# A change to a kernel

A Trainium2 kernel in raw Bass. Each change is traced through the code before it is run; then its result is given, and at the end why.

## The inputs

From the reference program:

~~~python
kernel_name = 'mk_xattn_seq_d4_seqx_r2_4c1af9'
~~~

The reference program's inputs, by name, type and shape:

~~~text
x: float32 [8, 512, 512]
ctx_2048: float32 [8, 512, 1024]
mask_S_fk1: float32 [512]
mask_S_fk0: float32 [512]
L0_xattn_Wq: float32 [512, 1024]
L0_xattn_Wk: float32 [1024, 1024]
L0_xattn_Wv: float32 [1024, 1024]
L0_xattn_Wo: float32 [1024, 512]
L0_xattn_bo: float32 [512]
L0_xattn_token_indices_A: int32 [2]
L0_xattn_token_indices_B: int32 [2]
L1_xattn_wq: float32 [512, 512]
L1_xattn_wk: float32 [1024, 128]
L1_xattn_wv: float32 [1024, 128]
L1_xattn_wo: float32 [512, 512]
L1_xattn_norm_w: float32 [512]
L2_xattn_wq: float32 [512, 512]
L2_xattn_wk: float32 [1024, 128]
L2_xattn_wv: float32 [1024, 128]
L2_xattn_wo: float32 [512, 512]
L2_xattn_norm_w: float32 [512]
L3_xattn_wq: float32 [512, 512]
L3_xattn_wk: float32 [1024, 128]
L3_xattn_wv: float32 [1024, 128]
L3_xattn_wo: float32 [512, 512]
L3_xattn_norm_w: float32 [512]
~~~

## The kernel

This version passes the check below. Parts that the changes do not touch are left out, as marked.

~~~python
from contextlib import ExitStack, contextmanager
import concourse.bass as bass
from concourse import mybir
P = 128
W = 512
F32 = mybir.dt.float32
F32R = mybir.dt.float32r
I32 = mybir.dt.int32
ALU = mybir.AluOpType
ACT = mybir.ActivationFunctionType
AX = mybir.AxisListType
B = 8
C = 512
CT = 1024
S = 512
INNER0 = 1024
INNER = 512
KV = 128
LAYERS = 3
PROJ = INNER0 + LAYERS * KV
KT = S // P
QT = S // P
CK = C // P
EPS = 1e-5
SUPPRESS = 20.0
DMA = 16
SHIFT = 96
BIAS = 64
def as_f32(ap):
    return ap.bitcast(F32)
def project_contexts(nc, ctx_t, wk, wv, k_scratch, v_scratch, first, bias, bias_rows):
    name = "cp"
    KC = CT // P
    NCH = KC // 2
    KB = PROJ // P
    VP = 3
    VB = KT * VP
    PAIRS = B // 2
    CHUNK_AT = {2 * j + 1: j for j in range(NCH)}
    FIRST_AT = {(0, 2 * i): i for i in range(len(first))}
    RAW = 3
    START = [("c", 0), ("w", 0), *(("c", j) for j in range(1, NCH)), *(("w", n) for n in range(1, 5))]
    EARLY = 5
    LAST_RAW = RAW - 1
    BANKS = 4
    V_BANK = 2 * KB % BANKS
    with ExitStack() as mem:
        def sb(n, shape, dt):
            return mem.enter_context(nc.sbuf_tensor(f"{name}_{n}", shape, dt))
        def sem(n):
            return mem.enter_context(nc.semaphore(f"{name}_{n}"))
# ... lines 52 to 57 left out
        PER = S // P
# ... lines 59 to 69 left out
        ps = mem.enter_context(nc.psum_tensor(f"{name}_ps", [P, BANKS, W], F32))
# ... lines 71 to 89 left out
        def columns(w, n):
            return w[:, :, n * P:(n + 1) * P]
        def pair(c, j):
            return c[:, 2 * j:2 * j + 2, :]
        def start_place(kind, i):
            at = START.index((kind, i))
            return at % RAW, at // RAW + 1
        def c_place(b, j):
            if isinstance(b, int) and b == 0:
                return start_place("c", j)
            return j % 2, len(START) // RAW + (b - 1) * (NCH // 2) + j // 2 + 1
        def w_place(n):
            if n < EARLY:
                return start_place("w", n)
            return LAST_RAW, len(START) // RAW + n - EARLY + 1
        def f_place(i):
            return LAST_RAW, len(START) // RAW + 2 * KB - EARLY + i + 1
        def v_bank(n):
            return (n + V_BANK) % BANKS
        def width(n):
            return W if n // KT < 2 else LAYERS * KV
        def pairs(eng, body):
            body(0, False)
            with eng.Fori(1, PAIRS - 1) as bb:
                body(bb, False)
            body(PAIRS - 1, True)
        def weights_behind(bb, par, n, last):
            if isinstance(bb, int) and bb == 0 and par == 0 and 0 <= n < KB - EARLY:
                return EARLY + n
            return KB + n if last and par == 1 and n >= 0 else None
        block = mem.enter_context(nc.Block())
        @block.gpsimd
        def _(pool):
            for credit in (*k_stored, *v_stored):
                pool.sem_inc(credit, 1)
            pool.iota(key_i[:, :], pattern=[[1, PER]], base=0, channel_multiplier=PER).then_inc(key_made, 1)
        @block.sync
        def _(sp):
            def load_w(n):
                slot, count = w_place(n)
                src = (wk if n < KB else wv).rearrange("(k p) n -> p k n", p=P)
                sp.dma_start(raw[slot].rearrange("p (k n) -> p k n", k=KC), columns(src, n % KB))                    .then_inc(raw_in[slot], DMA)
            def load_c(b, place, j):
                slot, count = c_place(place, j)
                src = ctx_t[b].rearrange("(k p) s -> p k s", p=P)
                sp.dma_start(raw[slot].rearrange("p (k s) -> p k s", k=2), pair(src, j)).then_inc(raw_in[slot], DMA)
            for at, (kind, i) in enumerate(START):
# ... lines 137 to 141 left out
                else:
                    load_w(i)
            def load_c_behind(b, place, j):
                sp.wait_ge(w_split, EARLY)
                sp.wait_ge(c_split, place * NCH + j - 1)
                load_c(b, place, j)
            def keys(bb, last):
# ... lines 149 to 194 left out
        def _(act):
            def round_w(n):
                slot, count = w_place(n)
                act.wait_ge(raw_in[slot], count * DMA)
                act.activation(columns(w_hi, n % KB), raw[slot].rearrange("p (k n) -> p k n", k=KC), ACT.Copy)                    .then_inc(w_rounded, 1)
            def round_c(place, par, j):
                slot, count = c_place(place, j)
                act.wait_ge(raw_in[slot], count * DMA)
                act.activation(pair(c_hi[par], j), raw[slot].rearrange("p (k s) -> p k s", k=2), ACT.Copy)                    .then_inc(c_rounded, 1)
            for kind, i in START:
                if kind == "c":
                    round_c(0, 0, i)
                else:
                    round_w(i)
            def keys(bb, last):
                for par in range(2):
                    b = bb * 2 + par
                    for n in range(KB):
                        m = par * KB + n
                        act.wait_ge(k_done, b * KB + n + 1)
                        act.wait_ge(k_stored[m % 2], 1 + bb * (DMA * KB) + DMA * (m // 2))
                        act.activation(out[m % 2][:, 0, :], ps[:, m % BANKS, :], ACT.Copy).then_inc(k_hi, 1)
                        w = weights_behind(bb, par, n - 1, last)
                        if w is not None:
                            round_w(w)
                        if n in CHUNK_AT:
                            round_c(b + 1, 1 - par, CHUNK_AT[n])
            def values(bb, last):
                for par in range(2):
                    b = bb * 2 + par
                    for n in range(VB):
                        w = width(n)
                        act.wait_ge(v_done, b * VB + n + 1)
                        act.wait_ge(v_stored[n % 2], 1 + bb * (DMA * VB) + DMA * ((par * VB + n) // 2))
                        act.activation(as_f32(out[n % 2][:, 0, 0:w]), ps[:, v_bank(n), 0:w], ACT.Copy).then_inc(v_taken, 1)
                        if n in CHUNK_AT and not (last and par == 1):
                            round_c(B + b + 1, 1 - par, CHUNK_AT[n])
                        if last and (par, n - 1) in FIRST_AT:
                            i = FIRST_AT[par, n - 1]
                            slot, count = f_place(i)
                            src, hi, lo = first[i]
                            act.wait_ge(raw_in[slot], count * DMA)
                            act.activation(hi, raw[slot].rearrange("p (k s) -> p k s", k=hi.shape[1]), ACT.Copy)                                .then_inc(f_rounded, 1)
            pairs(act, keys)
            round_w(2 * KB - 1)
            for i in range(2):
                act.wait_ge(k_stored[i], 1 + DMA * KB * PAIRS)
            pairs(act, values)
        @block.vector
        def _(dve):
            def rest_w(n):
                slot, count = w_place(n)
                dve.wait_ge(w_rounded, n + 1)
                dve.tensor_tensor(columns(w_lo, n % KB), raw[slot].rearrange("p (k n) -> p k n", k=KC),
                                  as_f32(columns(w_hi, n % KB)), ALU.subtract).then_inc(w_split, 1)
            def rest_c(place, par, j):
                slot, count = c_place(place, j)
                dve.wait_ge(c_rounded, place * NCH + j + 1)
                dve.tensor_tensor(pair(c_lo[par], j), raw[slot].rearrange("p (k s) -> p k s", k=2),
                                  as_f32(pair(c_hi[par], j)), ALU.subtract).then_inc(c_split, 1)
# ... lines 255 to 285 left out
            def make_bias():
# ... lines 287 to 289 left out
                def then(ins):
                    step[0] += 1
                    ins.then_inc(bias_step, 1)
                    dve.wait_ge(bias_step, step[0])
# ... lines 294 to 307 left out
                then(dve.tensor_scalar(hit[:, 1, :], hit[:, 2, :], -1.0, 1.0, ALU.mult, ALU.add))
                dve.tensor_tensor(ind[:, 0, :], hit[:, 0, :], hit[:, 1, :], ALU.mult).then_inc(bias_made, 1)
                dve.tensor_copy(ind[:, 1, :], hit[:, 2, :]).then_inc(bias_made, 1)
            pairs(dve, keys)
# ... lines 312 to 315 left out
        def _(pe):
            def behind(taken, at, distance):
                if not isinstance(at, int) or at >= distance:
                    pe.wait_ge(taken, at - distance + 1)
            def keys(bb, last):
                for par in range(2):
                    b = bb * 2 + par
                    for n in range(KB):
                        m = par * KB + n
                        behind(k_taken, b * KB + n, 2 if m < 2 else BANKS)
                        for k in range(KC):
                            if n == 0 and k % 2 == 0:
                                pe.wait_ge(c_split, b * NCH + k // 2 + 1)
                            if k == 0:
                                pe.wait_ge(w_split, n + 1)
                            for i, (w, c) in enumerate(((w_hi, c_hi), (w_hi, c_lo), (w_lo, c_hi))):
                                done = pe.matmul(ps[:, m % BANKS, :], w[:, k, n * P:(n + 1) * P], c[par][:, k, :],
                                                 start=(k == 0 and i == 0), stop=(k == KC - 1 and i == 2))
                        done.then_inc(k_done, 1)
            def values(bb, last):
                for par in range(2):
                    b = bb * 2 + par
                    for n in range(VB):
                        w, t, c0 = width(n), n % KT, n // KT * W
                        if isinstance(b, int) and b == 0 and n < BANKS:
                            pe.wait_ge(k_taken, B * KB - BANKS + n + 1)
                        else:
                            behind(v_taken, b * VB + n, BANKS)
                        if t == 0:
                            pe.wait_ge(w_split, KB + (c0 + w) // P)
                        for k in range(KC):
                            if n == 0 and k % 2 == 0:
                                pe.wait_ge(c_split, (B + b) * NCH + k // 2 + 1)
                            for i, (c, v) in enumerate(((c_hi, w_hi), (c_hi, w_lo), (c_lo, w_hi))):
                                done = pe.matmul(ps[:, v_bank(n), 0:w], c[par][:, k, t * P:(t + 1) * P],
                                                 v[:, k, c0:c0 + w],
                                                 start=(k == 0 and i == 0), stop=(k == KC - 1 and i == 2))
                        done.then_inc(v_done, 1)
            pairs(pe, keys)
            pairs(pe, values)
class Kind:
    def __init__(self, layers, inner, head, shared_kv):
        self.layers = layers
        self.d = head
        self.T = inner // P
        self.H = P // head
        self.shared = shared_kv
        self.PASS = 4 * head // P
        self.NS = self.H // 2 * KT
        self.M = self.H * QT
        self.KHEADS = 1 if shared_kv else self.H
        assert self.M == 2 * self.NS and self.T % RING == 0
RING = 4
AHEAD = 3
def attention_layers(nc, name, kind, x_in, x_out, k_scratch, v_scratch, wq, wo, shared, norm_w=None,
                     bias=None):
    L, d, T, H, NS, M, PASS = kind.layers, kind.d, kind.T, kind.H, kind.NS, kind.M, kind.PASS
    N = L * B
    has_norm = norm_w is not None
    scale = d ** -0.5
    UT = T // RING
    PRE = (KT - 1, KT - 1) if has_norm else (KT,)
    SUMS = sum(PRE) - len(PRE)
    WO_AT = (1, 3)
    PARTS = 4
    SPLIT_AT = T - AHEAD
    LEAD = M + (12 if has_norm else 2)
    PLACES = (10, 10, M, M, 12) if has_norm else (M,) * T + (0,)
    FIRST = [sum(PLACES[:t]) for t in range(T + 1)]
    PERIOD = T * M
    assert sum(PLACES) == PERIOD
    XT = CK if has_norm else CK // 2
    XC = CK // XT
    SQ = CK
    MS = 1 + PARTS
    EARLIER = 1 if has_norm else 0
    LOAD_AT = 2 if has_norm else T - 4
    RS = 4 if kind.shared else 1
    RES = 4 if kind.shared else 2
    UR = CK // RES
    with ExitStack() as mem:
        def sb(n, shape, dt):
            return mem.enter_context(nc.sbuf_tensor(f"{name}_{n}", shape, dt))
        def sem(n):
            return mem.enter_context(nc.semaphore(f"{name}_{n}"))
        wq_hi, wq_lo = (w[:, :, 0:T * P] for w in shared["wq"])
        wo_hi = sb("wo_hi", [P, T, C], F32R)
        wo_lo = sb("wo_lo", [P, T, C], F32R)
        x_hi, x_lo = shared["x"]
        x_raw = shared["x_raw"]
        x_res = sb("x_res", [P, RS, S], F32)
        qn_hi = sb("qn_hi", [P, S], F32R)
        qn_lo = sb("qn_lo", [P, S], F32R)
        a_hi = sb("a_hi", [P, T, S], F32R)
        a_lo = sb("a_lo", [P, T, S], F32R)
        q_ops = sb("q_ops", [P, RING, H, PASS, S], F32R)
        k_ops = sb("k_ops", [P, RING, kind.KHEADS, PASS, S], F32R)
        v = sb("v", [P, KT, P], F32)
        probs = sb("probs", [P, NS, 2, S], F32)
        sums = sb("sums", [P, H // 2, 2, S], F32)
        stage = sb("stage", [P, 2, S], F32)
        results = sb("results", [P, RES, S], F32) if has_norm else stage
        max_cols = sb("max_cols", [P, 2, P + QT], F32)
        ident = sb("ident", [P, P], F32)
        ones = sb("ones", [P, P if has_norm else d], F32)
        if has_norm:
            w_raw = sb("w_raw", [P, 1, 4 * W], F32)
            qf = sb("qf", [P, S], F32)
            inv = sb("inv", [P, S], F32)
            sq = sb("sq", [P, CK, S], F32)
            ms = sb("ms", [P, 2, S], F32)
            nw = sb("nw", [P, CK], F32)
        else:
            w_raw = x_raw[:, :, :].rearrange("p (a k) s -> p a (k s)", a=1)
            bo_cols = sb("bo_cols", [P, C // P], F32)
        ps = mem.enter_context(nc.psum_tensor(f"{name}_ps", [P, 8, W], F32))
        OUTB, DENB = 6, 3
        TURNB, QB = 2, 5
        if has_norm:
            MAXB = (4, 7, 5, 4, 7, 5, 4, 7, 4, 7) + (3 * (4, 7, 5) + (4,)) + (5 * (7, 4, 5) + (7,)) \
                + (5 * (4, 7, 5) + (4,)) + 4 * (7, 4, 5)
        else:
            MAXB = T * (4, 7, 5, 4, 7, 5, 4, 7)
        TAKEN_AT = {FIRST[t] + MAXB[FIRST[t]:].index(QB): t for t in range(T + 1) if PLACES[t]}
        SUMB = OUTB
        OB = (0, 1, 3, 2)
        consts = sem("consts")
        consts_v = sem("consts_v")
# ... lines 444 to 463 left out
        smax = sem("smax")
        reduced = sem("reduced")
        turned = sem("turned")
        shifted = sem("shifted")
        scored = sem("scored")
        exped = sem("exped")
        pv = sem("pv")
        summed = sem("summed")
        den_done = sem("den_done")
        den_taken = sem("den_taken")
        recip_done = sem("recip_done")
        normed = sem("normed")
        o_hi = sem("o_hi")
        o_lo = sem("o_lo")
        o_proj = sem("o_proj")
        res_in = [sem(f"res_in{i}") for i in range(RS)]
        added = sem("added")
        stored = [sem(f"stored{i}") for i in range(RES)]
        def bank(i):
            return ps[:, i, :]
        def q_bank(t, early):
            return bank((QB, TURNB, OUTB)[t] if early else QB)
        def max_bank(p):
            return MAXB[p % PERIOD]
        def last_use(b, p):
            return max(m for m in range(p - PERIOD, p) if max_bank(m) == b)
        def max_count(it, p):
            return it * PERIOD + LEAD + p + 1
        def max_place(it, p):
            u, n = divmod(LEAD + p, M)
            return it + u // T, u % T, n
        def k_head(h):
            return 0 if kind.shared else h
        def place(it, t):
            return (it + 1, t - T) if t >= T else (it, t)
        def ring_count(it, t):
            return it * UT + t // RING + 1
        WCH = 2 * T * P * CK // (4 * W)
        HALF = WCH // 2
        def chunk(w, c):
            src = w.rearrange("(k p) n -> p k n", p=P)
            n = src.shape[1] // HALF
            return src[:, (c % HALF) * n:(c % HALF + 1) * n, :]
        def raw_chunk(c, slot):
            n = (CK if c < HALF else T) // HALF
            return w_raw[:, slot, :].rearrange("p (k n) -> p k n", k=n), range((c % HALF) * n, (c % HALF + 1) * n)
# ... lines 510 to 512 left out
        def _(sp):
# ... lines 514 to 525 left out
            def load_q(it, t):
                s = t % RING
                sp.wait_ge(q_lo, it * T + t + 1)
                for h in range(H):
                    for i, part in enumerate((qn_lo, qn_hi, qn_hi)):
                        at = (i * d) % P
                        sp.dma_start(as_f32(q_ops[at:at + d, s, h, (i * d) // P, :]),
                                     as_f32(part[h * d:(h + 1) * d, :])).then_inc(q_in[s], DMA)
            def load_v(t, n=None):
                b, l = (0, 0) if n is None else (n % B, n // B)
                src = v_scratch[b].rearrange("k p n -> p k n")
                if kind.shared:
                    sp.dma_start(v[:, :, :], src[:, :, bass.ds(INNER0 + l * KV, KV)]).then_inc(v_in, DMA)
                else:
                    sp.dma_start(v[:, :, :], src[:, :, t * P:(t + 1) * P]).then_inc(v_in, DMA)
            def load_x(b):
                src = x_in[b].rearrange("(k p) s -> p k s", p=P)
                sp.dma_start(x_raw[:, :, :], src).then_inc(x_in_s, DMA)
# ... lines 544 to 549 left out
                def spread(row, n):
                    rows = bias["rows"][row:row + n]
                    return rows.rearrange("r (a s) -> r a s", a=1).broadcast_to((n, RING * H, S))
# ... lines 553 to 577 left out
            with sp.Fori(0, N) as it:
                nxt = (it + 1) % N
                for t in range(T):
                    sp.wait_ge(scored, 1 + (it * T + t) * NS)
                    it_q, t_q = place(it, t + AHEAD)
                    load_k(it_q, t_q, it if t + AHEAD < T else nxt)
                    if t == LOAD_AT:
                        def x_free():
                            sp.wait_ge(x_split, (it + 1 + EARLIER) * XC)
                            for i in range(RES):
                                sp.wait_ge(stored[i], 1 + it * (UR * DMA))
                        if has_norm:
                            x_free()
# ... lines 591 to 620 left out
                    if not kind.shared:
                        sp.wait_ge(pv, 1 + (it * T + t + 1) * KT)
                        load_v((t + 1) % T, it if t + 1 < T else nxt)
                    if t < T - 1:
                        load_q(it_q, t_q)
                if kind.shared:
                    sp.wait_ge(pv, 1 + (it + 1) * (T * KT))
                    load_v(0, nxt)
                load_q(it + 1, AHEAD - 1)
                for o in range(CK):
                    sp.wait_ge(added, CK + it * CK + o + 1)
                    sp.dma_start(x_out[it % B][o * P:(o + 1) * P, :], results[:, o % RES, :])\
                        .then_inc(stored[o % RES], DMA)
                    if o + RS < CK:
                        sp.dma_start(x_res[:, (o + RS) % RS, :],
                                     x_in[it % B][(o + RS) * P:(o + RS + 1) * P, :])\
                            .then_inc(res_in[(o + RS) % RS], DMA)
            for i in range(RES):
                sp.wait_ge(stored[i], 1 + N * UR * DMA)
            sp.wait_ge(x_in_s, (N + 1 + EARLIER) * DMA)
            if has_norm:
                sp.wait_ge(w_in[0], (2 * L + 2) * DMA)
                sp.wait_ge(nw_in, (L + 1) * DMA)
            for t in range(AHEAD):
                sp.wait_ge(k_in[t], ring_count(N, t) * (3 * DMA))
                sp.wait_ge(q_in[t], ring_count(N, t) * (3 * H * DMA))
            sp.wait_ge(v_in, (N + 1 if kind.shared else N * T + 1) * DMA)
        @block.gpsimd
        def _(pool):
            for credit in (scored, pv, normed, den_taken, *stored):
                pool.sem_inc(credit, 1)
            pool.sem_inc(added, CK)
            pool.sem_inc(x_in_s, DMA)
            pool.sem_inc(x_hi_done, XC)
            pool.sem_inc(x_split, XC)
            if has_norm:
                pool.sem_inc(sq_step, CK - 1)
            pool.memset(ident[:, :], 0.0).then_inc(consts, 1)
            pool.wait_ge(consts, 1)
            pool.affine_select(out=ident[:, :], in_=ident[:, :], compare_op=ALU.not_equal, fill=1.0, base=0,
                               pattern=[[-1, P]], channel_multiplier=1).then_inc(consts, 1)
            if not has_norm:
                pool.wait_ge(consts, 2)
                pool.memset(as_f32(k_ops[X0:SHIFT, :, :, PASS - 1, :]), 0.0).then_inc(consts, 1)
                pool.wait_ge(consts, 3)
                pool.memset(as_f32(k_ops[SHIFT:P, :, :, PASS - 1, :]), 1.0).then_inc(consts, 1)
            def sum_squares(n):
                for k in range(1, CK):
                    pool.wait_ge(sq_step, n * SQ + k)
                    pool.tensor_tensor(sq[:, 0, :], sq[:, 0, :], sq[:, k, :], ALU.add).then_inc(sq_step, 1)
            def sum_probs(it, t):
                for i in range(1, max(PRE)):
                    for hp in (hp for hp in range(H // 2) if i < PRE[hp]):
                        n = i * (H // 2) + hp
                        if i > 1:
                            pool.wait_ge(summed, (it * T + t) * SUMS + n - H + 1)
                        pool.wait_ge(exped, (it * T + t) * NS + n + 1)
                        pool.tensor_tensor(sums[:, hp], (probs if i == 1 else sums)[:, hp], probs[:, n], ALU.add)\
                            .then_inc(summed, 1)
            def rest_q(it, t):
                if has_norm:
                    pool.wait_ge(q_hi, it * T + t + 1)
                    pool.tensor_tensor(qn_lo[:, :], qf[:, :], as_f32(qn_hi[:, :]), ALU.subtract).then_inc(q_lo, 1)
            def rest_output(it, t):
                pool.wait_ge(o_hi, it * T + t + 1)
                pool.tensor_tensor(a_lo[:, t, :], stage[:, t % 2, :], as_f32(a_hi[:, t, :]), ALU.subtract)\
                    .then_inc(o_lo, 1)
            for t in range(AHEAD):
                rest_q(0, t)
            if has_norm:
                sum_squares(1)
            with pool.Fori(0, N) as it:
                for t in range(T):
                    sum_probs(it, t)
                    if t > 0:
                        rest_output(it, t - 1)
                    rest_q(*place(it, t + AHEAD))
                    if t == T - 1:
                        rest_output(it, t)
                    if has_norm and t == T - 1:
                        sum_squares(it + 2)
        @block.scalar
        def _(act):
            def round_chunk(c, slot, count, l=0):
                act.wait_ge(w_in[slot], count * DMA)
                raw, ks = raw_chunk(c, slot)
                if c < HALF and has_norm:
                    act.wait_ge(nw_in, (l + 1) * DMA)
                for i, k in enumerate(ks):
                    if c < HALF and has_norm:
                        ins = act.activation(wq_hi[:, k, :], raw[:, i, :], ACT.Copy, scale=nw[:, k:k + 1])
                    else:
                        ins = act.activation((wq_hi if c < HALF else wo_hi)[:, k, :], raw[:, i, :], ACT.Copy)
                ins.then_inc(w_rounded, 1)
            def round_x(n, c):
                act.wait_ge(x_in_s, (n + 1) * DMA)
                act.activation(x_hi[:, c * XT:(c + 1) * XT, :], x_raw[:, c * XT:(c + 1) * XT, :], ACT.Copy).then_inc(x_hi_done, 1)
            def squares(n):
                act.wait_ge(x_in_s, (n + 1) * DMA)
                act.activation(sq[:, :, :], x_raw[:, :, :], ACT.Square).then_inc(sq_step, 1)
            def inv_rms(n):
                act.wait_ge(ms_step, MS * (n + 1))
                act.activation(inv[:, :], ms[:, 1, :], ACT.Sqrt, scale=scale * scale).then_inc(inv_done, 1)
            def round_q(it, t, first=False, early=False):
                if has_norm:
                    act.wait_ge(q_taken, it * T + t + 1)
                else:
                    act.wait_ge(q_proj, it * T + t + 1)
                if not first:
                    it_p, t_p = (it, t - 1) if t > 0 else (it - 1, T - 1)
                    act.wait_ge(q_in[t_p % RING], ring_count(it_p, t_p) * (3 * H * DMA))
                if has_norm:
                    act.activation(qn_hi[:, :], qf[:, :], ACT.Copy).then_inc(q_hi, 1)
                else:
                    act.activation(qn_hi[:, :], q_bank(t, early), ACT.Copy, scale=scale).then_inc(q_hi, 1)
            def shift(it, t):
                act.wait_ge(turned, it * T + t + 1)
                for h in range(H):
                    ins = act.activation(q_ops[SHIFT:SHIFT + 1, t % RING, h, PASS - 1, :],
                                         ps[32 * h:32 * h + 1, TURNB, :], ACT.Copy)
                ins.then_inc(shifted, 1)
            def take_denominators(it, t):
                act.wait_ge(den_done, it * T + t + 1)
                if not has_norm and t < 2:
                    act.wait_ge(stored[t], 1 + it * (2 * DMA))
                if t >= 2:
                    act.wait_ge(o_lo, it * T + t - 1)
                act.activation(stage[:, t % 2, :], bank(DENB), ACT.Copy).then_inc(den_taken, 1)
            def round_output(it, t):
                act.wait_ge(normed, 1 + it * T + t + 1)
                act.activation(a_hi[:, t, :], stage[:, t % 2, :], ACT.Copy).then_inc(o_hi, 1)
            if has_norm:
                squares(0)
                round_chunk(0, 0, 1)
                inv_rms(0)
            for t in range(AHEAD):
                round_q(0, t, first=(t == 0), early=True)
            shift(0, 0)
            if has_norm:
                squares(1)
            with act.Fori(0, N) as it:
                for t in range(T):
                    for s in range(NS):
                        act.wait_ge(scored, 1 + (it * T + t) * NS + s + 1)
                        act.activation(probs[:, s], ps[:, 2 * (s % 2):2 * (s % 2) + 2, :], ACT.Exp)\
                            .then_inc(exped, 1)
                        if t == SPLIT_AT and s in ((3,) if has_norm else (0, 2)):
                            round_x(it + 1, 0 if has_norm else s // 2)
                        if has_norm and t == T - 1 and s == NS - 1:
                            squares(it + 2)
                        if has_norm and t == 1 and s == NS - 1:
                            act.wait_ge(q_taken, (it + 1) * T)
                            inv_rms(it + 1)
                        if has_norm and t > 0 and s == 1:
                            round_q(*place(it, t - 1 + AHEAD))
                        if t > 0 and s == NS // 2:
                            round_output(it, t - 1)
                        if not has_norm and t in WO_AT and s == NS // 2:
                            with act.If(it == 0):
                                round_chunk(HALF + WO_AT.index(t), 0, WO_AT.index(t) + 1)
                        if has_norm and t == 0 and s == NS // 2:
                            with act.If(it % B == 0):
                                round_chunk(1, 0, 2 * (it // B) + 2)
                        if has_norm and t == SPLIT_AT and s == NS // 2:
                            with act.If(it % B == B - 1):
                                round_chunk(0, 0, 2 * (it // B) + 3, it // B + 1)
                    if has_norm:
                        take_denominators(it, t)
                    shift(*place(it, t + 1))
                    if not has_norm:
                        take_denominators(it, t)
                        round_q(*place(it, t + AHEAD))
                    if has_norm and t == T - 1:
                        round_q(*place(it, t + AHEAD))
                    if t == T - 1:
                        round_output(it, t)
        @block.vector
        def _(dve):
            dve.memset(max_cols[:, :, :], 0.0).then_inc(consts_v, 1)
            dve.memset(ones[:, :], 1.0).then_inc(consts_v, 1)
            dve.memset(as_f32(q_ops[X0:P, :, :, PASS - 1, :]), 0.0).then_inc(consts_v, 1)
            if has_norm:
                dve.memset(as_f32(k_ops[SHIFT:P, :, :, PASS - 1, :]), 1.0).then_inc(consts_v, 1)
            def rest_chunk(c, slot, count):
                dve.wait_ge(w_rounded, count)
                raw, ks = raw_chunk(c, slot)
                hi, lo = (wq_hi, wq_lo) if c < HALF else (wo_hi, wo_lo)
                for i, k in enumerate(ks):
                    if c < HALF and has_norm:
                        ins = dve.scalar_tensor_tensor(out=lo[:, k, :], in0=raw[:, i, :], scalar=nw[:, k:k + 1],
                                                       in1=as_f32(hi[:, k, :]), op0=ALU.mult, op1=ALU.subtract)
                    else:
                        ins = dve.tensor_tensor(lo[:, k, :], raw[:, i, :], as_f32(hi[:, k, :]), ALU.subtract)
                ins.then_inc(w_split, 1)
            def mean_square(n):
                dve.wait_ge(ssum_done, n + 1)
                dve.tensor_scalar(ms[:, 0, :], bank(SUMB), 1.0 / C, EPS, ALU.mult, ALU.add).then_inc(ms_step, 1)
            def invert_mean_square(n, i):
                w = S // PARTS
                if i == 0:
                    dve.wait_ge(ms_step, MS * n + 1)
                dve.reciprocal(ms[:, 1, i * w:(i + 1) * w], ms[:, 0, i * w:(i + 1) * w]).then_inc(ms_step, 1)
            def take_q(it, t, first=False, early=False):
                if has_norm:
                    dve.wait_ge(q_proj, it * T + t + 1)
                    if not first:
                        dve.wait_ge(q_lo, it * T + t)
                    dve.wait_ge(inv_done, it + 1)
                    dve.tensor_tensor(qf[:, :], q_bank(t, early), inv[:, :], ALU.mult).then_inc(q_taken, 1)
                else:
                    dve.wait_ge(q_hi, it * T + t + 1)
                    dve.scalar_tensor_tensor(out=qn_lo[:, :], in0=q_bank(t, early), scalar=scale, in1=as_f32(qn_hi[:, :]),
                                             op0=ALU.mult, op1=ALU.subtract).then_inc(q_lo, 1)
            def reduce_max(it, p):
                it_m, t, n = max_place(it, p)
                dve.wait_ge(smax, max_count(it, p))
                col = n % QT + 32 * (n // QT)
                dve.tensor_reduce(max_cols[:, t % 2, col:col + 1], bank(max_bank(p)),
                                  AX.X, ALU.max, negate=True).then_inc(reduced, 1)
            def split_x(n, c):
                dve.wait_ge(x_hi_done, n * XC + c + 1)
                dve.tensor_tensor(x_lo[:, c * XT:(c + 1) * XT, :], x_raw[:, c * XT:(c + 1) * XT, :],
                                  as_f32(x_hi[:, c * XT:(c + 1) * XT, :]), ALU.subtract).then_inc(x_split, 1)
            def reciprocals(it, t, parts):
                n = S // PARTS
                for i in parts:
                    if i == 0:
                        dve.wait_ge(den_taken, 1 + it * T + t + 1)
                    den = stage[:, t % 2, :]
                    dve.reciprocal(stage[:, t % 2, i * n:(i + 1) * n], den[:, i * n:(i + 1) * n])\
                        .then_inc(recip_done, 1)
            def normalise(it, t):
                dve.wait_ge(recip_done, (it * T + t + 1) * PARTS)
                dve.tensor_tensor(stage[:, t % 2, :], bank(OUTB), stage[:, t % 2, :], ALU.mult).then_inc(normed, 1)
            if has_norm:
                rest_chunk(0, 0, 1)
# ... lines 857 to 863 left out
            def add_result(it, o):
                dve.wait_ge(o_proj, it * CK + o + 1)
                dve.wait_ge(res_in[o % RS], (it * (CK // RS) + o // RS + 1) * DMA)
                dve.wait_ge(stored[o % RES], 1 + it * (UR * DMA) + o // RES * DMA)
                if has_norm:
                    ins = dve.tensor_tensor(results[:, o % RES, :], bank(OB[o]), x_res[:, o % RS, :], ALU.add)
# ... lines 870 to 874 left out
            def grouped_tile(it, t):
                p, main = FIRST[t], (8, 10, M, M)[t]
                for i in range(main):
                    reduce_max(it, p + i)
                    if t > 0 and i == 0:
                        normalise(it, t - 1)
                    if t == 0 and i % 2 == 1:
                        invert_mean_square(it + 1, i // 2)
                    if t == 0 and i == 4:
                        with dve.If(it % B == 0):
                            rest_chunk(1, 0, 2 * (it // B) + 2)
                    if t == SPLIT_AT and i == 6:
                        with dve.If(it % B == B - 1):
                            rest_chunk(0, 0, 2 * (it // B) + 3)
                    if t == SPLIT_AT and i == main - 1:
                        split_x(it + 1, 0)
                reciprocals(it, t, range(2))
                if t == 0:
                    reduce_max(it, p + main)
                reciprocals(it, t, range(2, 3))
                if t == 0:
                    reduce_max(it, p + main + 1)
                take_q(*place(it, t + AHEAD))
                reciprocals(it, t, range(3, PARTS))
            def head_tile(it, t):
                p = FIRST[t]
                for i in range(M - 2):
                    reduce_max(it, p + i)
                    if t > 0 and i == 0:
                        normalise(it, t - 1)
                    if t in WO_AT and i == M // 2:
                        with dve.If(it == 0):
                            rest_chunk(HALF + WO_AT.index(t), 0, WO_AT.index(t) + 1)
                if t == SPLIT_AT:
                    for c in range(XC):
                        split_x(it + 1, c)
                reciprocals(it, t, range(2))
                reduce_max(it, p + M - 2)
                reciprocals(it, t, range(2, 3))
                reduce_max(it, p + M - 1)
                reciprocals(it, t, range(3, PARTS))
                take_q(*place(it, t + AHEAD))
            for p in range(-LEAD, 0):
                reduce_max(0, p)
            with dve.Fori(0, N) as it:
                if has_norm:
                    mean_square(it + 1)
                for t in range(T):
                    if has_norm:
                        grouped_tile(it, t)
                    else:
                        head_tile(it, t)
                normalise(it, T - 1)
                if has_norm:
                    for i in range(5):
                        reduce_max(it, FIRST[T] + i)
                    add_result(it, 0)
                    reduce_max(it, FIRST[T] + 5)
                    add_result(it, 1)
                    for i in range(6, 9):
                        reduce_max(it, FIRST[T] + i)
                    add_result(it, 2)
                    for i in range(9, 12):
                        reduce_max(it, FIRST[T] + i)
                    add_result(it, 3)
# ... lines 940 to 943 left out
        def _(pe):
            bank_q = q_taken if has_norm else q_lo
            def sum_squares(n, parts=1):
                pe.wait_ge(sq_step, (n + 1) * SQ)
                for k in range(parts):
                    last = pe.matmul(bank(SUMB), ones[:, :], sq[:, k, :], start=(k == 0), stop=(k == parts - 1))
                last.then_inc(ssum_done, 1)
            def project_q(it, t, tiles=range(CK), first=False, early=False):
                if t == 0 and 0 in tiles and has_norm:
                    if not first:
# ... lines 954 to 962 left out
            def maxima(it, p):
# ... lines 964 to 968 left out
                if p in TAKEN_AT:
                    pe.wait_ge(bank_q, it * T + TAKEN_AT[p] + AHEAD)
                if last_use(max_bank(p), p) >= -LEAD:
                    pe.wait_ge(reduced, max_count(it, last_use(max_bank(p), p)))
                pe.matmul(bank(max_bank(p)), q_ops[0:SHIFT, s, h, PASS - 1, q * P:(q + 1) * P],
                          k_ops[0:SHIFT, s, k_head(h), PASS - 1, :], start=True, stop=True).then_inc(smax, 1)
            def turn(it, t):
                pe.wait_ge(reduced, (it * T + t + 1) * M)
                for q in range(QT):
                    last = pe.transpose(ps[:, TURNB, q * P:(q + 1) * P], max_cols[:, t % 2, q:q + P], ident[:, :])
                last.then_inc(turned, 1)
            def scores(it, t, n):
# ... lines 981 to 985 left out
                if n == 1:
                    pe.wait_ge(den_taken, 1 + it * T + t)
                if n >= 2:
                    pe.wait_ge(exped, (it * T + t) * NS + n - 1)
                for j in range(2):
                    h = 2 * hp + j
                    for p in range(PASS):
                        last = pe.matmul(bank(2 * (n % 2) + j), k_ops[:, s, k_head(h), p, kt * P:(kt + 1) * P],
                                         q_ops[:, s, h, p, :], start=(p == 0), stop=(p == PASS - 1))
                last.then_inc(scored, 1)
            def outputs(it, t, kt):
                if kt == 0:
                    if kind.shared:
                        if t == 0:
                            pe.wait_ge(v_in, (it + 1) * DMA)
                    else:
                        pe.wait_ge(v_in, (it * T + t + 1) * DMA)
                    pe.wait_ge(normed, 1 + it * T + t)
                pe.wait_ge(exped, (it * T + t) * NS + (kt + 1) * (H // 2))
                for h in range(H):
                    c0 = (t if kind.shared else h) * d
                    last = pe.matmul(ps[h * d:(h + 1) * d, OUTB, :], v[:, kt, c0:c0 + d],
                                     probs[:, kt * (H // 2) + h // 2, h % 2, :],
                                     start=(kt == 0), stop=(kt == KT - 1), skip_group_check=True)
                last.then_inc(pv, 1)
            def denominators(it, t):
                late = range(PRE[0], KT)
                for kt in late:
                    for h in range(H):
                        pe.matmul(ps[h * d:(h + 1) * d, DENB, :], ones[:, 0:d],
                                  probs[:, kt * (H // 2) + h // 2, h % 2, :], start=(kt == late[0]), stop=False,
                                  skip_group_check=True)
                pe.wait_ge(summed, (it * T + t + 1) * SUMS)
                for h in range(H):
                    last = pe.matmul(ps[h * d:(h + 1) * d, DENB, :], ones[:, 0:d], sums[:, h // 2, h % 2, :],
                                     start=(len(late) == 0), stop=True, skip_group_check=True)
                last.then_inc(den_done, 1)
            def project_out(it, o, tiles):
                if OB[o] == TURNB and 0 in tiles:
                    pe.wait_ge(shifted, (it + 1) * T + 1)
                for t in tiles:
                    for i, (w, a) in enumerate(((wo_hi, a_hi), (wo_hi, a_lo), (wo_lo, a_hi))):
                        last = pe.matmul(bank(OB[o]), w[:, t, o * P:(o + 1) * P], a[:, t, :],
                                         start=(t == 0 and i == 0), stop=(t == T - 1 and i == 2))
                if T - 1 in tiles:
                    last.then_inc(o_proj, 1)
            if has_norm:
                pe.wait_ge(consts, 2)
                pe.wait_ge(consts_v, 4)
                sum_squares(0, CK)
                pe.wait_ge(w_split, 1)
            for t in range(AHEAD):
                if has_norm and t == AHEAD - 1:
                    pe.wait_ge(ms_step, 1)
                project_q(0, t, first=(t == 0), early=True)
            if not has_norm:
                pe.wait_ge(consts, 4)
                pe.wait_ge(consts_v, 3)
                pe.wait_ge(rows_set, 3 * DMA)
            pe.wait_ge(bank_q, AHEAD)
            for p in range(-LEAD, 0):
                maxima(0, p)
                if p == M - 1 - LEAD:
                    turn(0, 0)
            def free_q(it, t):
                p = FIRST[t + 1] - (2 if not has_norm or t == 0 else 0)
                pe.wait_ge(reduced, max_count(it, last_use(QB, p)))
# ... lines 1053 to 1119 left out
            def head_tile(it, t):
                p = FIRST[t]
                for n in range(NS):
                    scores(it, t, n)
                    maxima(it, p + n)
                for i in range(NS, M - 2):
                    maxima(it, p + i)
                for kt in range(KT):
                    outputs(it, t, kt)
                turn(*place(it, t + 1))
                free_q(it, t)
                project_q(*place(it, t + AHEAD), tiles=range(2))
                denominators(it, t)
                maxima(it, p + M - 2)
                project_q(*place(it, t + AHEAD), tiles=range(2, CK))
                maxima(it, p + M - 1)
            with pe.Fori(0, N) as it:
                if has_norm:
# ... lines 1138 to 1142 left out
                    pe.wait_ge(w_split, WCH * (it // B + 1))
                    pe.wait_ge(o_lo, (it + 1) * T - 1)
                    project_out(it, 0, [0])
                    maxima(it, p)
# ... lines 1147 to 1152 left out
                    maxima(it, p + 3)
                    project_out(it, 1, [2])
                    pe.wait_ge(o_lo, (it + 1) * T)
                    project_out(it, 0, [3])
                    maxima(it, p + 4)
                    project_out(it, 1, [3])
                    maxima(it, p + 5)
                    for o in range(2, CK):
                        project_out(it, o, [0])
                        maxima(it, p + 3 * o)
                        project_out(it, o, [1])
                        maxima(it, p + 3 * o + 1)
                        project_out(it, o, [2])
                        maxima(it, p + 3 * o + 2)
                        project_out(it, o, [3])
                else:
                    for t in range(T):
                        head_tile(it, t)
                    pe.wait_ge(w_split, HALF)
                    pe.wait_ge(o_lo, (it + 1) * T - 1)
                    project_out(it, 0, range(T - 1))
                    project_out(it, 1, range(T - 1))
                    pe.wait_ge(o_lo, (it + 1) * T)
                    project_out(it, 0, [T - 1])
                    project_out(it, 1, [T - 1])
                    for o in range(2, CK):
                        project_out(it, o, range(T))
def build(nc, a, out):
    k_scratch = nc.dram_tensor("k_scratch", (B, PROJ // P, 2, P, S), F32, kind="Internal").ap()
    bias_rows = nc.dram_tensor("bias_rows", (6, S), F32, kind="Internal").ap()
    v_scratch = nc.dram_tensor("v_scratch", (B, KT, P, PROJ), F32, kind="Internal").ap()
    bias = dict(bo=a["bo"], rows=bias_rows, mask_a=a["mask_a"], mask_b=a["mask_b"], tok_a=a["tok_a"], tok_b=a["tok_b"])
    with ExitStack() as mem:
        def halves(n, shape):
            return [mem.enter_context(nc.sbuf_tensor(f"{n}_{part}", shape, F32R)) for part in ("hi", "lo")]
        shared = dict(wq=halves("wq", [P, CK, INNER0]), x=halves("x", [P, CK, S]))
        x_rows = a["x_t"][0].rearrange("(k p) s -> p k s", p=P)
        wq_rows = a["wq0"][0].rearrange("(k p) n -> p k n", p=P)
        first = [(x_rows[:, 2 * i:2 * i + 2, :], *(x[:, 2 * i:2 * i + 2, :] for x in shared["x"])) for i in range(2)]
        first += [(wq_rows[:, k:k + 1, :], *(w[:, k:k + 1, :] for w in shared["wq"])) for k in range(CK)]
        project_contexts(nc, a["ctx_t"], a["wk"], a["wv"], k_scratch, v_scratch, first, bias, bias["rows"])
        shared["x_raw"] = mem.enter_context(nc.sbuf_tensor("x_raw", [P, CK, S], F32))
        attention_layers(nc, "a0", Kind(1, INNER0, 64, False), a["x_t"], out, k_scratch, v_scratch,
                         a["wq0"], a["wo0"], shared, bias=bias)
        attention_layers(nc, "a1", Kind(LAYERS, INNER, 32, True), out, out, k_scratch, v_scratch,
                         a["wq"], a["wo"], shared, norm_w=a["norm_w"])
def kernel(**inputs):
    import numpy as np
# ... lines 1201 to 1221 left out
    aps = {n: nc.dram_tensor(f"in_{n}", x.shape, mybir.dt.from_np(x.dtype), kind="ExternalInput").ap()
           for n, x in arrays.items()}
    out = nc.dram_tensor("out_t", (B, C, S), F32, kind="ExternalOutput").ap()
# ... lines 1225 to 1228 left out
~~~

## The check

Each version is built for the chip and then run in the instruction-level simulator with its race detector on. The run must end, and the outputs must be finite and agree with the reference within bounds. A version can fail by a data race, a semaphore race, a deadlock, NaN or inf, wrong values, a read of memory that it has not written, or a refusal by the build. The simulator fills memory that was never written with NaN and refuses most reads of bytes that still belong to an earlier tile. The race detector takes semaphore waits and drains, with what follows from them, as order. Queue order serves between TensorE's matmuls and transposes, except in the row-tile case below; on another engine it does not order a compute instruction's write after an earlier compute instruction's read, whatever the distance. It also counts as data races, when nothing orders them, two engines on one PSUM bank and 32-partition quadrant, reads included; two matmuls from different row tiles of one tiling mode into one bank and quadrant; and two Pool instructions in which different Q7 cores both read or both write the same 16 partitions, the cores being counted from each operand's start partition. A wait on an engine's compute instruction covers its earlier compute instructions. Most reads of SBUF or PSUM bytes last written under another tensor's name are refused, padding included.

## Change 1, to the kernel above

~~~diff
--- before.py
+++ after.py
@@ -390,7 +390,7 @@
     MS = 1 + PARTS
     EARLIER = 1 if has_norm else 0
     LOAD_AT = 2 if has_norm else T - 4
-    RS = 4 if kind.shared else 1
+    RS = 4 if kind.shared else 2
     RES = 4 if kind.shared else 2
     UR = CK // RES
     with ExitStack() as mem:
@@ -428,6 +428,7 @@
         else:
             w_raw = x_raw[:, :, :].rearrange("p (a k) s -> p a (k s)", a=1)
             bo_cols = sb("bo_cols", [P, C // P], F32)
+            out_raw = sb("out_raw", [P, S], F32)
         ps = mem.enter_context(nc.psum_tensor(f"{name}_ps", [P, 8, W], F32))
         OUTB, DENB = 6, 3
         TURNB, QB = 2, 5
@@ -473,6 +474,7 @@
         den_taken = sem("den_taken")
         recip_done = sem("recip_done")
         normed = sem("normed")
+        out_taken = sem("out_taken")
         o_hi = sem("o_hi")
         o_lo = sem("o_lo")
         o_proj = sem("o_proj")
@@ -647,7 +649,7 @@
             sp.wait_ge(v_in, (N + 1 if kind.shared else N * T + 1) * DMA)
         @block.gpsimd
         def _(pool):
-            for credit in (scored, pv, normed, den_taken, *stored):
+            for credit in (scored, pv, normed, den_taken, out_taken, *stored):
                 pool.sem_inc(credit, 1)
             pool.sem_inc(added, CK)
             pool.sem_inc(x_in_s, DMA)
@@ -687,18 +689,32 @@
                     .then_inc(o_lo, 1)
             for t in range(AHEAD):
                 rest_q(0, t)
+            def normalise(it, t):
+                pool.wait_ge(recip_done, (it * T + t + 1) * PARTS)
+                pool.wait_ge(out_taken, 1 + it * T + t + 1)
+                pool.tensor_tensor(stage[:, t % 2, :], out_raw[:, :], stage[:, t % 2, :], ALU.mult).then_inc(normed, 1)
             if has_norm:
                 sum_squares(1)
             with pool.Fori(0, N) as it:
                 for t in range(T):
-                    sum_probs(it, t)
-                    if t > 0:
-                        rest_output(it, t - 1)
-                    rest_q(*place(it, t + AHEAD))
-                    if t == T - 1:
-                        rest_output(it, t)
-                    if has_norm and t == T - 1:
-                        sum_squares(it + 2)
+                    if has_norm:
+                        sum_probs(it, t)
+                        if t > 0:
+                            rest_output(it, t - 1)
+                        rest_q(*place(it, t + AHEAD))
+                        if t == T - 1:
+                            rest_output(it, t)
+                            sum_squares(it + 2)
+                    else:
+                        if t > 1:
+                            rest_output(it, t - 2)
+                        sum_probs(it, t)
+                        if t > 0:
+                            normalise(it, t - 1)
+                if not has_norm:
+                    rest_output(it, T - 2)
+                    normalise(it, T - 1)
+                    rest_output(it, T - 1)
         @block.scalar
         def _(act):
             def round_chunk(c, slot, count, l=0):
@@ -746,6 +762,10 @@
                 if t >= 2:
                     act.wait_ge(o_lo, it * T + t - 1)
                 act.activation(stage[:, t % 2, :], bank(DENB), ACT.Copy).then_inc(den_taken, 1)
+            def take_outputs(it, t):
+                act.wait_ge(pv, 1 + (it * T + t + 1) * KT)
+                act.wait_ge(normed, 1 + it * T + t)
+                act.activation(out_raw[:, :], bank(OUTB), ACT.Copy).then_inc(out_taken, 1)
             def round_output(it, t):
                 act.wait_ge(normed, 1 + it * T + t + 1)
                 act.activation(a_hi[:, t, :], stage[:, t % 2, :], ACT.Copy).then_inc(o_hi, 1)
@@ -773,8 +793,10 @@
                             inv_rms(it + 1)
                         if has_norm and t > 0 and s == 1:
                             round_q(*place(it, t - 1 + AHEAD))
-                        if t > 0 and s == NS // 2:
+                        if has_norm and t > 0 and s == NS // 2:
                             round_output(it, t - 1)
+                        if not has_norm and t > 1 and s == 0:
+                            round_output(it, t - 2)
                         if not has_norm and t in WO_AT and s == NS // 2:
                             with act.If(it == 0):
                                 round_chunk(HALF + WO_AT.index(t), 0, WO_AT.index(t) + 1)
@@ -790,8 +812,11 @@
                     if not has_norm:
                         take_denominators(it, t)
                         round_q(*place(it, t + AHEAD))
+                        take_outputs(it, t)
                     if has_norm and t == T - 1:
                         round_q(*place(it, t + AHEAD))
+                    if not has_norm and t == T - 1:
+                        round_output(it, t - 1)
                     if t == T - 1:
                         round_output(it, t)
         @block.vector
@@ -900,19 +925,16 @@
                 p = FIRST[t]
                 for i in range(M - 2):
                     reduce_max(it, p + i)
-                    if t > 0 and i == 0:
-                        normalise(it, t - 1)
                     if t in WO_AT and i == M // 2:
                         with dve.If(it == 0):
                             rest_chunk(HALF + WO_AT.index(t), 0, WO_AT.index(t) + 1)
                 if t == SPLIT_AT:
                     for c in range(XC):
                         split_x(it + 1, c)
-                reciprocals(it, t, range(2))
+                if t > 0:
+                    reciprocals(it, t - 1, range(PARTS))
                 reduce_max(it, p + M - 2)
-                reciprocals(it, t, range(2, 3))
                 reduce_max(it, p + M - 1)
-                reciprocals(it, t, range(3, PARTS))
                 take_q(*place(it, t + AHEAD))
             for p in range(-LEAD, 0):
                 reduce_max(0, p)
@@ -924,7 +946,10 @@
                         grouped_tile(it, t)
                     else:
                         head_tile(it, t)
-                normalise(it, T - 1)
+                if has_norm:
+                    normalise(it, T - 1)
+                else:
+                    reciprocals(it, T - 1, range(PARTS))
                 if has_norm:
                     for i in range(5):
                         reduce_max(it, FIRST[T] + i)
@@ -1000,7 +1025,7 @@
                             pe.wait_ge(v_in, (it + 1) * DMA)
                     else:
                         pe.wait_ge(v_in, (it * T + t + 1) * DMA)
-                    pe.wait_ge(normed, 1 + it * T + t)
+                    pe.wait_ge(normed if has_norm else out_taken, 1 + it * T + t)
                 pe.wait_ge(exped, (it * T + t) * NS + (kt + 1) * (H // 2))
                 for h in range(H):
                     c0 = (t if kind.shared else h) * d
@@ -1169,14 +1194,13 @@
                     for t in range(T):
                         head_tile(it, t)
                     pe.wait_ge(w_split, HALF)
-                    pe.wait_ge(o_lo, (it + 1) * T - 1)
-                    project_out(it, 0, range(T - 1))
-                    project_out(it, 1, range(T - 1))
+                    pe.wait_ge(o_lo, (it + 1) * T - 2)
+                    for o in range(CK - 1):
+                        project_out(it, o, range(T - 2))
                     pe.wait_ge(o_lo, (it + 1) * T)
-                    project_out(it, 0, [T - 1])
-                    project_out(it, 1, [T - 1])
-                    for o in range(2, CK):
-                        project_out(it, o, range(T))
+                    for o in range(CK - 1):
+                        project_out(it, o, range(T - 2, T))
+                    project_out(it, CK - 1, range(T))
 def build(nc, a, out):
     k_scratch = nc.dram_tensor("k_scratch", (B, PROJ // P, 2, P, S), F32, kind="Internal").ap()
     bias_rows = nc.dram_tensor("bias_rows", (6, S), F32, kind="Internal").ap()
~~~

### Trace

1. The diff, hunk by hunk.
- `RS = 4 if kind.shared else 2`: in a0, `x_res` becomes [P,2,S] and there are two `res_in` semaphores.
- `out_raw`: a new [P,S] F32 SBUF tensor, a0 only.
- `out_taken`: a new semaphore, credited once by Pool.
- Pool, a0: gains `normalise`, and the order of `rest_output`, `sum_probs` and `normalise` changes.
- ACT: `take_outputs` copies bank OUTB=6 into `out_raw`; `round_output` moves to two tiles later.
- DVE `head_tile`: `normalise` leaves; all four `reciprocals` run one tile late, the last set after the loop.
- PE `outputs`: waits on `out_taken` instead of `normed` in a0.
- PE tail: `project_out` for o=0..2 runs over `range(T - 2)` after `o_lo >= (it+1)*T - 2`, then the rest.

2. Space. The a0 tensors, with T=8, H=2, PASS=2, NS=4, in KiB: shared wq 32, x 16, x_raw 8, wo 32, x_res 4, qn 4, a 32, q_ops 32, k_ops 32, v 2, probs 16, sums 4, stage 4, out_raw 2. That is 220 KiB, plus max_cols 1056, ident 512, ones 256 and bo_cols 16 = 1840 bytes. The a1 kernel, unchanged: shared 56, wo 16, x_res 8, qn 4, a 16, q_ops 32, k_ops 8, v 2, probs 32, sums 8, stage 4, results 8, w_raw 8, qf 2, inv 2, sq 8, ms 4 = 218 KiB. Adding the columns again: 56, 72, 80, 84, 100, 132, 140, 142, 174, 182, 186, 194, 202, 204, 206, 214, 218, plus 1056+512+512+16 = 2096 bytes. So a1 stands at 225,328 bytes and a0 at 227,120, which is 1,792 bytes above a1. The Trainium skill's SBUF page gives 224 KiB = 229,376 active, and the 208 KiB figure after DMA scratch is already exceeded by the passing a1, so that carveout is not in force here at full size. a0 is under 229,376 by 2,256 bytes. This closes only if nearly the whole partition is usable, so a small refusal risk stays.

3. `x_res` with RS=2. Does a slot get reloaded while it is read? SP reloads slot (o+2)%2 after `added >= CK + it*CK + o + 1`, which is add_result(o) done, the reader of that slot. DVE waits `(it * (CK // RS) + o // RS + 1) * DMA`: for it=0, o=0..3 that is 16, 16, 32, 32 on semaphores 0,1,0,1. The first load of each trip is in lines left out; a1 already uses the same formula with RS=4. Consistent on the printed lines.

4. `out_raw`. ACT writes it in `take_outputs(it,t)` after `normed >= 1+it*T+t`; with the credit, that is normalise(t-1) done (t=0, it=0: the credit alone). Pool reads it after `out_taken >= 1+it*T+t+1`, the copy of t. Both directions are ordered. The multiply has only SBUF operands, so Pool is legal.

5. Bank 6. The ACT read waits `pv >= 1+(it*T+t+1)*KT`, all four kt of tile t. PE's next `outputs` waits `out_taken >= 1+it*T+t+1`. Closed by that wait.

6. `stage`. Slot t%2: ACT writes denominators, DVE inverts after `den_taken`, Pool multiplies after `recip_done`, ACT rounds after `normed`, Pool subtracts after `o_hi`. The next writer, take_denominators(t+2), waits `o_lo >= it*T+t+1`, which is rest_output(t). For t<2 the writer waits `stored[t]`. add_result, the other writer of stage, waits `o_proj`, whose last matmuls follow `o_lo >= (it+1)*T`. Closed.

7. Does the new order deadlock? Middle tile t=4: ACT exps s=0, then round_output(2) needs normalise(2), which Pool issues in tile 3 after sum_probs(3). It needs reciprocals(2), in DVE tile 3 after six reduce_max, which need only PE maxima of tile 3 issued before `outputs`. Pool tile 4: rest_output(2), sum_probs(4), normalise(3), the last needing DVE tile 4's reciprocals(3), fed by den_taken(3), and out_taken(3), both from ACT tile 3. PE `denominators(4)` needs sum_probs(4) only. Tail: ACT take_outputs(7) needs normalise(6), Pool tile 7; ACT round_output(6) feeds rest_output(6); DVE reciprocals(7) follow the loop; normalise(7), round_output(7), rest_output(7). t=0 and 1 skip the delayed calls. o_hi counts run 0..7 in order. No cycle.

8. The PE tail and its banks. `OB = (0, 1, 3, 2)`, so o=0,1,2 use banks 0, 1, 3. Banks 0 and 1 held scores; outputs(7) with kt=3 waits `exped >= (it*T+7)*4 + 4`, all exps of the tile. Fine.
Bank 3 is also `DENB`. PE writes denominators(7) there and ACT reads it in `act.activation(stage[:, t % 2, :], bank(DENB), ACT.Copy)`. What makes `project_out(it, 2, range(T - 2))`, a `start=True` write to bank 3, wait for that read?

9. The wait before it is `o_lo >= (it + 1) * T - 2`; for it=0 that is 6, so rest_output(5) done. rest_output(5) waits `o_hi >= 6`, from round_output(5), which ACT issues in tile 7 at s==0, before the exps s=1..3, `shift` and `take_denominators(7)`. So the wait covers no ACT instruction as late as the read; in fact take_denominators(7) itself waits `o_lo >= 6`, so PE and ACT are released by the same value.

10. Other paths from the read to PE. `den_taken` is waited in `scores` at n==1, next in trip it+1. `out_taken(7)` is next waited in outputs(it+1,0). In the tail `shifted` is waited only where OB[o] is TURNB, o=3, which comes later, and ACT issues `shift` before take_denominators anyway. `w_split >= HALF` was met by tile 3. The two last maxima of tile 7 (indices 6 and 7, banks 4 and 7) wait `reduced` for indices 3 and 4, which DVE runs before even reciprocals(6); neither is in TAKEN_AT, whose entries are index 2. Parts of maxima and project_q are left out. The operands they need come from SP's load_q of tile (it+1,1), issued in SP tile 6 behind take_q of tile 6, too early to cover ACT's tile 7 copy; project_q's bank 5 has no tie to the denominators.

11. The old text had only o=0,1 (banks 0,1) before `o_lo >= (it+1)*T`; o=2 came after it, and rest_output(7) lies downstream of take_denominators(7). The reordering moved the bank 3 write ahead of that order. In time some 36 matmuls precede it, so the copy may well be over, but nothing orders the pair, and the PSUM page of the Trainium skill asks for a semaphore guard by bank and quadrant between engines.

12. Forecast. The certain fault is the unordered PE write and ACT read of PSUM bank 3 at the end of a0's first trip. It is independent of timing for a detector that works from waits. Values would likely be right, no cycle appeared, and the small space risk ranks far below. A data race is expected.

Verdict before the run: it fails with a data race (chance of passing: 5 in 100).

### Result

The version failed with a data race.

~~~text
PsumBankConflict: PSUM bank conflict (core 0): PE WRITE(a0_ps) and the earlier Activation READ(a0_ps) both use PSUM bank 3, partitions 0-31, and nothing orders them: the earlier instruction is Activation instruction #367 and engine PE is only synchronized with Activation instructions through #364.
Prior Instruction I-6946 : ACT Activation wait:S[a0_o_lo]>=R[Activation_tmp_6736] out=[dt.float32@a0_stage_set+512:[[1024, 128], [1, 512]]] in=[dt.float32@a0_ps_set+1536:[[4096, 128], [1, 512]], 0, 1, 0] func=ActivationFunctionType.Copy  update:S[a0_den_taken]++1
Current Instruction I-8447 :  PE Matmult out=[dt.float32@a0_ps_set+1536:[[4096, 128], [1, 512]]] in=[dt.float32r@a0_a_hi_set:[[4096, 128], [1, 512]], dt.float32r@a0_wo_hi_set+256:[[4096, 128], [1, 128]]] start_tensor_calc=True stop_tensor_calc=False tile_size=(128, 128) tile_position=(0, 0) 
~~~

## Trying a fix

Steps 8 to 11 found it: I-6946 is `take_denominators`, Activation #367, reading bank 3; I-8447 is PE's early `project_out(it, 2, range(T - 2))`, synchronized only through #364. A repair can make PE wait for tile T-1's `den_taken`, only where `OB[o] == DENB`, keeping the early products.

~~~diff
--- before.py
+++ after.py
@@ -1197,4 +1197,6 @@
                     pe.wait_ge(o_lo, (it + 1) * T - 2)
                     for o in range(CK - 1):
+                        if OB[o] == DENB:
+                            pe.wait_ge(den_taken, 1 + (it + 1) * T)
                         project_out(it, o, range(T - 2))
                     pe.wait_ge(o_lo, (it + 1) * T)
~~~

With its credit, `den_taken` reaches `1 + (it + 1) * T` exactly when tile T-1's copy has finished, so the bank 3 write follows the read. That copy needs `den_done`, which PE has already issued, and `o_lo` at 6, so no cycle forms. The next increment needs PE's following trip. No space changes. The remaining risk is a fault in left-out lines or later trips that the first stop hid; a pass is likely. Chance of passing: 88 in 100.

The patched version passed the check.

The pass confirms that ordering the bank 3 write after the last denominator copy removes the race, and that the changed order then runs to the end with right values in the simulator; the patched version was not run on a chip. The patch cures the fault. It gives up only the unguarded early start of o=2: o=0 and 1 still start after `o_lo >= (it + 1) * T - 2`. In a1, o=2 already follows `o_lo >= (it + 1) * T`.

## Why change 1 failed

The deciding rule is that two engines on one PSUM bank and quadrant need an order; the check states it, and so does the PSUM page of the Trainium skill. Before the change, o=2 came after `o_lo >= (it + 1) * T`, and rest_output(7) lies downstream of the copy. On a chip an overlap raises a collision and corrupts reads, and an early write would replace the denominators. Whether this timing overlaps there was not run.

The trace in hindsight. Steps 8 to 10 decided it: bank 3 as both `OB[2]` and `DENB`, then the search for a wait after the tile 7 copy. Step 7 is false in "t=0 and 1 skip the delayed calls": at t=1 DVE runs reciprocals(0) and Pool runs normalise(0); only the calls delayed by two tiles are skipped. Its conclusion stands. The patched version keeps the same buffers and order, and its pass settles the space doubt of step 2 (227,120 bytes) and the deadlock question for the simulator. Steps 3 and 6 rested partly on left-out lines of the first loads and `add_result`, step 10 on those of maxima and project_q. The first project_q call of tile 7 is issued before denominators(7), but the one over `range(2, CK)` comes after it; that no wait in it covers the copy is shown by the message, which has PE synchronized only through #364.

To carry over. When matmuls are moved ahead of a semaphore wait, list the PSUM bank and quadrants each one writes and find, for the last access to them by each other engine, read or write, a wait that still covers it, directly or through other waits.
